# A change to a kernel

A Trainium2 kernel in raw Bass. Each change is traced through the code before it is run; then its result is given, and at the end why.

## The inputs

From the reference program:

~~~python
kernel_name = 'mk_gps_d2_gnn_r8_e9a270'
~~~

The reference program's inputs, by name, type and shape:

~~~text
x: float32 [1250, 512]
src: int32 [21250]
dst: int32 [21250]
L0_gnn_Wl1: float32 [512, 512]
L0_gnn_bl1: float32 [512]
L0_gnn_Wr1: float32 [512, 512]
L0_gnn_Wl2: float32 [512, 512]
L0_gnn_bl2: float32 [512]
L0_gnn_Wr2: float32 [512, 512]
L0_mix_Wq: float32 [512, 512]
L0_mix_Wk: float32 [512, 512]
L0_mix_Wv: float32 [512, 512]
L0_mix_W1: float32 [512, 512]
L0_mix_W2: float32 [512, 512]
L0_ffn_Wg: float32 [512, 8]
L0_ffn_bg: float32 [8]
L0_ffn_W1: float32 [8, 512, 256]
L0_ffn_b1: float32 [8, 256]
L0_ffn_W2: float32 [8, 256, 512]
L0_ffn_b2: float32 [8, 512]
L1_gnn_W1: float32 [512, 1024]
L1_gnn_b1: float32 [1024]
L1_gnn_W2: float32 [1024, 512]
L1_gnn_b2: float32 [512]
L1_mix_W_qk: float32 [1024, 512]
L1_ffn_ln_g: float32 [512]
L1_ffn_ln_b: float32 [512]
L1_ffn_Wq: float32 [512, 512]
L1_ffn_Wk: float32 [512, 512]
L1_ffn_Wv: float32 [512, 512]
L1_ffn_Wo: float32 [512, 512]
L1_ffn_qn_g: float32 [64]
L1_ffn_kn_g: float32 [64]
L1_ffn_gate_W: float32 [512, 8]
L1_ffn_gate_b: float32 [8]
L1_ffn_W1: float32 [8, 512, 256]
L1_ffn_b1: float32 [8, 256]
L1_ffn_W2: float32 [8, 256, 512]
L1_ffn_b2: float32 [8, 512]
~~~

## The kernel

This version passes the check below. Parts that the changes do not touch are left out, as marked.

~~~python
from contextlib import ExitStack
import concourse.bass as bass
from concourse import mybir
F32 = mybir.dt.float32
F32R = mybir.dt.float32r
BF16 = mybir.dt.bfloat16
F16 = mybir.dt.float16
I32 = mybir.dt.int32
ALU = mybir.AluOpType
ACT = mybir.ActivationFunctionType
AX_X = mybir.AxisListType.X
N = 1250
D = 512
TILE = 125
NT = N // TILE
FB = D // 128
CH = [(0, 500), (500, 500), (1000, 250)]
E = 8
HID = 256
HEADS, DH = 8, 64
# ... lines 21 to 24 left out
LASTWIN = N - WIN
# ... lines 26 to 29 left out
def build(nc, x, src, dst, L0_gnn_Wl1, L0_gnn_bl1, L0_gnn_Wr1, L0_gnn_Wl2, L0_gnn_bl2, L0_gnn_Wr2,
# ... lines 31 to 37 left out
    with ctx:
        def at(name, shape, dt, offset):
            return nc.alloc_sbuf_tensor_at(name, shape, dt, offset=offset)
# ... lines 41 to 59 left out
        SLOT = 20480
        S = [A0 + 50016 + SLOT * k for k in range(6)]
        WA0 = S[5] + SLOT
        WB0 = WA0 + 16384
        M0 = WB0 + 16384
        CNTB = at("CNTB", [128, N], F32, M0)
        ident = at("ident", [128, 128], F32, M0 + 5024)
        identb = at("identb", [128, 128], BF16, M0 + 5536)
        causal = at("causal", [125, 125], BF16, M0 + 5792)
        m = M0 + 6048
        LNS = [at(f"LNS{r}", [125, 16], F32, m + 64 * r) for r in range(2)]
# ... lines 71 to 79 left out
        xnT = Pair("xnT", [128, FB, N], S[2], SLOT)
# ... lines 81 to 93 left out
        WA = Pair("WA", [128, FB, D], WA0)
        WB = Pair("WB", [128, FB, D], WB0)
        ctxp = Pair("ctx", [128, FB, D], A0)
        kT = [at(f"kT{r}", [128, N], F32, A0 + 16384 + 5024 * r) for r in range(2)]
# ... lines 98 to 103 left out
        AT = at("AT", [125, NT, N], F32R, A0)
        AT32 = at("AT32", [125, NT, N], F32, A0)
# ... lines 106 to 108 left out
        grpI = at("grpI", [GROUPS, N], I32, e0 + 2048)
        srcR = at("srcR", [85, 2, 125], F32, e0 + 7072)
        dstR = at("dstR", [85, 2, 125], F32, e0 + 8096)
        grpR = at("grpR", [GROUPS, N], F32, e0 + 9120)
# ... lines 113 to 120 left out
        iota = at("iota", [125, N], F16, e1)
        iotaw = at("iotaw", [125, WIN], F16, e1 + 2528)
        onesR = at("onesR", [125, 128], F32R, e0 + 2048)
        ohs = [at(f"ohs{r}", [125, N], BF16, e1 + 7808 + 2528 * r) for r in range(NOH)]
# ... lines 125 to 131 left out
        hT = Pair("hT", [128, FB, N], S[4], SLOT)
        inv0 = at("inv0", [128, N], F32, S[4])
        INVB = at("INVB", [128, N], F32, WB0)
        sc = [at(f"sc{r}", [128, 500], F32, WB0 + 5024 + 2016 * r) for r in range(2)]
        xw = [at(f"xw{r}", [125, D], F32, WA0 + 2048 * r) for r in range(WIDE)]
        xnw = [at(f"xnw{r}", [125, D], F32, WA0 + 8192 + 2048 * r) for r in range(2)]
        BIAS = 32
        acc = at("acc", [125, NT, D], F32, S[0])
        hE = [Pair(f"hE{r}", [128, 2, N], S[4 + r], 10016) for r in range(2)]
        W1P = [Pair(f"mW1{r}", [128, FB, HID], (WA0, WB0)[r]) for r in range(2)]
        W2P = [Pair(f"mW2{r}", [128, 2, D], (WA0, WB0)[r] + 8192) for r in range(2)]
# ... lines 143 to 153 left out
        gT = [Pair(f"gT{s}", [E, N], (S[5], A0)[s], 5024) for s in range(2)]
# ... lines 155 to 161 left out
        xq = [at(f"xq{r}", [125, D], F32, S[5] + 16384 + 2048 * r) for r in range(2)]
        q2 = [Pair(f"q2_{r}", [128, FB, QC], S[1] + 8064 * r, 4032) for r in range(2)]
        zT = Pair("zT", [128, FB, N], S[2], SLOT)
        h1T = Pair("h1T", [128, FB, N], S[1], lo_at=S[5])
        y3 = Pair("y3", [125, NT, D], S[4], lo_at=S[0])
        xg = [at(f"xg{r}", [125, D], F32, (S[1], S[1] + 2048, S[1] + 16384, S[1] + 18432)[r]) for r in range(WIDE)]
        xnA = [at(f"xnA{r}", [125, D], F32, S[1] + 4096 + 2048 * r) for r in range(2)]
        xnB = [at(f"xnB{r}", [125, D], F32, S[1] + 8192 + 2048 * r) for r in range(2)]
        b2B = at("b2B", [125, D], F32, S[1] + 12288)
        gt_ = at("gt", [125, D], F32, S[1] + 14336)
        hxT = Pair("hxT", [128, FB, N], S[2], SLOT)
        QA = at("QA", [128, HEADS, N], F32R, A0)
        QA32 = AsF32(QA)
        KA = at("KA", [128, HEADS, N], F32R, S[0])
        KA32 = AsF32(KA)
        KLO = at("KLO", [128, FB, N], F32R, S[4])
        V32 = at("V32", [125, NT, D], F32, S[5])
        V = Pair("V", [125, NT, D], S[2], SLOT)
        sqr = [at(f"sqr{r}", [125, D], F32, A0 + 40000 + 2048 * r) for r in range(2)]
# ... lines 181 to 190 stand in the diff
        negm = at("negm", [125, NT, 2], F32, XA + 9344)
        ones64 = at("ones64", [125, DH], F32, XA + 9440)
        maskall = at("maskall", [125, 125], BF16, XA + 9696)
        OT32 = at("OT32", [128, FB, N], F32, S[5])
        OT = at("OT", [128, FB, 2, N], F32R, A0)
        yT = Pair("yT", [128, FB, N], S[2], SLOT)
        def dram(name, shape):
            return nc.dram_tensor(name, shape, F32, kind="Internal").ap()
        torch_w = {"Wl1": L0_gnn_Wl1, "Wr1": L0_gnn_Wr1, "Wl2": L0_gnn_Wl2, "Wr2": L0_gnn_Wr2,
                   "Wqk0": L1_mix_W_qk[0:D, :], "Wqk1": L1_mix_W_qk[D:2 * D, :]}
        WT = {k: dram("WT_" + k, (D, D)) for k in torch_w}
        xa = dram("x_mixed", (N, D))
        xb = dram("x_r2", (N, D))
        xc = dram("x_one", (N, D))
        xd = dram("x_two", (N, D))
        xe = dram("x_mix1", (N, D))
        xf = dram("x_three", (N, D))
        def sem(name):
            return ctx.enter_context(nc.semaphore(name))
        filled = [sem(f"filled{b}") for b in range(BANKS)]
        drained = [sem(f"drained{b}") for b in range(BANKS)]
        hi_done = sem("hi_done")
        dve_step, act_step, pool_step = sem("dve_step"), sem("act_step"), sem("pool_step")
# ... lines 214 to 238 left out
        moe_in = [sem("moe0_in"), sem("moe1_in")]
        iota_ready = sem("iota_ready")
        wg_hi, wg_ready = sem("wg_hi"), sem("wg_ready")
        lg_less, lg_exp, gate_ready = sem("lg_less"), sem("lg_exp"), sem("gate_ready")
        hid_done, hid_hi, hid_ready = sem("hid_done"), sem("hid_hi"), sem("hid_ready")
        w_in = [[sem(f"w{m + 1}_in{r}") for m in range(2)] for r in range(2)]
        w_hi = [sem(f"w{m + 1}_hi") for m in range(2)]
        w_ready = [sem(f"w{m + 1}_ready") for m in range(2)]
        bias_placed = sem("bias_placed")
        x2_sum, xn2_lo = sem("x2_sum"), sem("xn2_lo")
        k_min, k_exped, k_hi, k_ready, k_used = (sem(n) for n in ("k_min", "k_exped", "k_hi", "k_ready", "k_used"))
        q_min, q_exped, q_hi, q_ready = (sem(n) for n in ("q_min", "q_exped", "q_hi", "q_ready"))
        kacc_done, self_loops = sem("kacc_done"), sem("self_loops")
        xs_whole, xs_scaled, xs_hi, xs_ready = (sem(n) for n in ("xs_whole", "xs_scaled", "xs_hi", "xs_ready"))
        z_hi, z_ready = sem("z_hi"), sem("z_ready")
        h1_hi, h1_ready = sem("h1_hi"), sem("h1_ready")
        y3_hi, y3_ready = sem("y3_hi"), sem("y3_ready")
        b2_in, x3_sum = sem("b2_in"), sem("x3_sum")
        hx_hi, hx_ready = sem("hx_hi"), sem("hx_ready")
        v_hi, v_ready = sem("v_hi"), sem("v_ready")
# ... lines 259 to 264 stand in the diff
        place, uses = {}, [0] * BANKS
        def plan(key, bank_):
            uses[bank_] += 1
            assert key not in place
            place[key] = (bank_, uses[bank_])
        ring_at = [0]
        def plan_ring(keys, ring=tuple(range(BANKS))):
            for key in keys:
                plan(key, ring[ring_at[0] % len(ring)])
                ring_at[0] += 1
        WORK = [("wt", w, ib) for w in ("k", "2") for ib in range(FB)] + [("vec",)]
        WORK += [("mi", b) for b in range(FB)] + [("g", b) for b in range(FB)]
        WORK += [("wt", "q", ib) for ib in range(FB)]
        def work_after(i):
            return WORK[2 * i:2 * i + 2] if i < NT - 1 else WORK[2 * i:]
        for i in range(NT):
            plan_ring([("xt", 0, i)] + work_after(i))
        for b in range(FB + 1):
            if b == 0:
                plan_ring([("k", 0, c) for c in range(3)])
# ... lines 285 to 355 left out
        NQ = N // QC
# ... lines 357 to 369 left out
                plan_ring([("xt", 4, i - 2)])
            if i >= 3:
                plan_ring([("pv", i - 3)])
        HX = [(f, c) for f in range(FB) for c in range(3)]
        PIECES = [(a, i, q) for i in range(NT) for a in range(2) for q in range(i // 4 + 1)]
        def piece_width(i, q):
            return min(4, i + 1 - 4 * q) * TILE
        def pieces_of(i):
            return [("mx", 0, *p) for p in PIECES if p[1] == i]
        def max_work(b):
            return [("mx", b, *p) for p in PIECES] + [("mt", b, c) for c in range(3)]
        for w in ("q", "k"):
            for i in range(NT + 1):
                if i < NT:
                    plan_ring([("p" + w, i)])
                if i >= 1:
                    plan_ring([("t" + w, i - 1)])
                if w == "k" and i >= 3:
                    plan_ring(pieces_of(i - 3))
        plan_ring(pieces_of(NT - 2) + pieces_of(NT - 1) + [("mt", 0, c) for c in range(3)])
# ... lines 390 to 395 stand in the diff
        def valid(c, j):
            o, w = CH[c]
            return (2 * TILE if TILE * j - o >= 2 * TILE else 0), w
        def chunk_after(g):
            if g >= LAG:
                b, c, a, j = STEPS[g - LAG]
                if a == 1 and j == last_key(c):
                    return (b, c)
            return None
        ring_at[0] = 0
        ov_no = [0]
        between = []
        for g in range(len(STEPS) + LAG):
            if g < len(STEPS):
                plan(("sT", g), g % 3)
                if g % PER_PAIR == 0 and STEPS[g][0] + 1 < FB:
                    between = max_work(STEPS[g][0] + 1)
            if g >= LAG:
                b, c, a, j = STEPS[g - LAG]
                if j == 0:
# ... lines 416 to 425 left out
        def bank(key):
            return PS[:, place[key][0], :]
        def completed(eng, key, later=0):
            b, n = place[key]
            eng.wait_ge(filled[b], later + n)
        def carried(eng, key, later=0):
            b, n = place[key]
            eng.wait_ge(drained[b], later + n)
        def drain(ins, key):
            ins.then_inc(drained[place[key][0]], 1)
        def natural(w):
            return w.rearrange("(b p) n -> p b n", p=128)
        def row(v, parts=TILE):
            return v.rearrange("(a n) -> a n", a=1).broadcast_to((parts, v.shape[0]))
# ... lines 440 to 464 left out
        act_his, dve_los = [], []
        block = ctx.enter_context(nc.Block())
        @block.sync
        def _(sp):
# ... lines 469 to 474 left out
            def load_vectors():
# ... lines 476 to 481 left out
                for name, v in (("qn_g", L1_ffn_qn_g), ("kn_g", L1_ffn_kn_g)):
                    for h in range(2):
                        sp.dma_start(vecs[COL[name]:COL[name] + 1, h * DH:(h + 1) * DH],
# ... lines 485 to 513 left out
            for i in range(NT + 1):
# ... lines 515 to 523 left out
                if i >= 1:
                    carried(sp, ("mo", i - 1))
                    sp.dma_start(xav[i - 1], xt_[(i - 1) % 2][:]).then_inc(x_out[(i - 1) % 2], 16)
                    for _, name, ib in torch_after(i - 1):
                        if ib == FB - 1:
                            store_transpose(names.index(name))
# ... lines 530 to 541 left out
            def load_transposed(name):
                n = names.index(name)
# ... lines 544 to 631 left out
            completed(sp, ("sT", 2 * PER_PAIR - 1))
# ... lines 633 to 646 left out
        def _(pool):
            steps = [0]
            def link(ins):
                steps[0] += 1
                ins.then_inc(pool_step, 1)
                pool.wait_ge(pool_step, steps[0])
            link(pool.memset(ident[:], 0.0))
            pool.affine_select(out=ident[:], in_=ident[:], compare_op=ALU.not_equal, fill=1.0, base=0,
# ... lines 655 to 661 left out
            link(pool.tensor_copy(identb[:], ident[:]))
            def rounded(pair):
                was = pair.lo32[:]
                none = zero[0:was.shape[0], 0:1].broadcast_to((was.shape[0], was.shape[1] * was.shape[2]))\
# ... lines 666 to 677 left out
            link(pool.iota(iota[:], pattern=[[1, N]], base=0, channel_multiplier=0,
# ... lines 679 to 693 left out
            def split_gate_weights(s):
                pool.wait_ge(moe_in[s], 48)
                for n, pair in enumerate((WgP[s], b2P[s])):
# ... lines 697 to 727 left out
                    x_plus_acc(0, i + 2)
                pool.wait_ge(ln_hi, NT + i + 1)
                pool.tensor_tensor(xn2.lo[:, i, :], xnm[i % 2][:], xn2.hi32[:, i, :], ALU.subtract)\
                    .then_inc(xn2_lo, 1)
            split("Wqk1")
            pool.wait_ge(xn2_lo, NT)
            completed(pool, ("xt", 2, NT - 1))
            for i in range(NT - WIDE, NT):
                x_stored(pool, ("xm0", i))
            pool.memset(kacc[:], 0.0).then_inc(kacc_done, 1)
            for i in range(NT):
                if i == 1:
                    split("Wqk0")
                carried(pool, ("k2", i))
                pool.wait_ge(kacc_done, i + 1)
                pool.tensor_tensor(kacc[:], kacc[:], kx[i % 3][:], ALU.add).then_inc(kacc_done, 1)
            completed(pool, ("kv", FB - 1))
            for i in range(NT):
                pool.tensor_tensor(xn2.lo32[:, i, :], xn2.hi32[:, i, :], xn2.lo[:, i, :].bitcast(F32), ALU.add)\
# ... lines 747 to 753 stand in the diff
                pool.wait_ge(v_hi, i + 1)
                pool.tensor_tensor(V.lo[:, i, :], V32[:, i, :], V.hi32[:, i, :], ALU.subtract).then_inc(v_ready, 1)
            wo_work = [(part, kb) for kb in range(FB) for part in ("hi", "lo")]
            def split_wo(n):
                part, kb = wo_work[n]
                if part == "hi":
                    pool.wait_ge(wo_in, 16)
                    pool.tensor_tensor(Wo.hi[:, kb, :], Wo.lo32[:, kb, :], zero[:, 0:1].broadcast_to((128, D)),
                                       ALU.add).then_inc(wo_hi, 1)
                else:
                    pool.wait_ge(wo_hi, kb + 1)
                    pool.tensor_tensor(Wo.lo[:, kb, :], Wo.lo32[:, kb, :], Wo.hi32[:, kb, :], ALU.subtract)\
                        .then_inc(wo_ready, 1)
            for g, (b, c, a, j) in enumerate(STEPS):
                carried(pool, ("sT", g))
                off, w = valid(c, j)
                if j == 0:
                    if (b, c) != (0, 0):
                        completed(pool, ("ss", *((b, c - 1) if c else (b - 1, 2))))
                    pool.tensor_tensor(sacc[a][:, 0:w], P[g % NP][:, 0:w], zero[0:TILE, 0:1].broadcast_to((TILE, w)),
                                       ALU.add).then_inc(p_added, 1)
                else:
                    pool.wait_ge(p_added, g)
                    pool.tensor_tensor(sacc[a][:, off:w], sacc[a][:, off:w], P[g % NP][:, off:w], ALU.add)\
# ... lines 778 to 785 left out
        def _(act):
            def hi(key, dst_, src_):
                completed(act, key)
                act_his.append(key)
                act.activation(dst_, src_, ACT.Copy).then_inc(hi_done, 1)
            def ln_sqrt(s, i):
                n = lnno[(s, i)]
                st = LNS[n % 2]
                act.wait_ge(ln_var, n + 1)
                act.activation(st[:, 9:10], st[:, 8:9], ACT.Sqrt).then_inc(ln_std, 1)
# ... lines 796 to 799 left out
            def work_hi(key):
# ... lines 801 to 803 left out
                elif key[0] == "mi":
                    b = key[1]
                    act.wait_ge(mi_sum, b + 1)
                    act.activation(MI.hi[:, b, :], MI.lo32[:, b, :], ACT.Copy).then_inc(mi_hi, 1)
# ... lines 808 to 810 left out
            for i in range(NT + 1):
                if i + 1 < NT:
                    ln_sqrt(0, i + 1)
                if i < NT:
                    act.wait_ge(ln_xnf, i + 1)
                    act.activation(xn.hi[:, i, :], xnf[i % 2][:], ACT.Copy).then_inc(ln_hi, 1)
# ... lines 817 to 820 left out
            def k_exp(b):
# ... lines 822 to 825 left out
                for c, (o, w) in enumerate(CH):
# ... lines 827 to 830 left out
            for b in range(FB + 1):
                if b + 1 < FB:
                    k_exp(b + 1)
                if b < FB:
# ... lines 835 to 842 left out
                    drain(act.activation(c1f[:], bank(("c1", b)), ACT.Copy), ("c1", b))
                    hi(("c1t", b), c1[b % 2].hi[:], bank(("c1t", b)).rearrange("p (c d) -> p c d", c=FB))
                if b > 0:
                    carried(act, ("cx", b - 1))
                    act.activation(ctxp.hi[:, b - 1, :], cxt[:], ACT.Copy).then_inc(cx_hi, 1)
# ... lines 848 to 855 left out
            for i in range(NT):
                if i + 1 < NT:
                    q_exp(i + 1)
                for key in torch_after(i):
                    _, name, ib = key
                    n = names.index(name)
# ... lines 862 to 864 left out
                    drain(act.activation(wout[n % 2][:, ib, :], bank(key), ACT.Copy), key)
# ... lines 866 to 904 left out
            for f in range(FB):
                for c, (o, w) in enumerate(CH):
# ... lines 907 to 911 left out
            for f in range(FB):
                for c, (o, w) in enumerate(CH):
# ... lines 914 to 926 left out
            def acc_starts(s):
                for c, (o, w) in enumerate(CH):
                    hi(("gt", s, c), gT[s].hi[:, o:o + w], bank(("gt", s, c))[0:E, 0:w])
                for i in range(NT):
                    key = ("ac", s, i)
                    completed(act, key)
                    drain(act.activation(acc[:, i, :], bank(key)[0:TILE, :], ACT.Copy), key)
            def hidden(s, e, e_, later, func):
                act.wait_ge(bias_placed, e_ + (E * s + 1))
                for f in range(2):
                    if f == 1 and e == 0:
                        gate_exp(s)
                    for c, (o, w) in enumerate(CH):
# ... lines 940 to 953 left out
            for i in range(NT + 1):
                if i + 1 < NT:
                    ln_sqrt(2, i + 1)
                if i < NT:
                    act.wait_ge(ln_xnf, lnno[(2, i)] + 1)
                    act.activation(xn2.hi[:, i, :], xnm[i % 2][:], ACT.Copy).then_inc(ln_hi, 1)
                if i >= 1:
                    ln_T_hi(2, i - 1, xnT)
            for i in range(NT):
# ... lines 963 to 967 left out
                act.activation(kp[i % 2].hi[:], kx[i % 3][:], ACT.Copy).then_inc(k_hi, 1)
# ... lines 969 to 975 left out
            def q_his(g, f):
                carried(act, ("q2", g, f))
                act.activation(q2[g % 2].hi[:, f, :], q2[g % 2].lo32[:, f, :], ACT.Copy).then_inc(q_hi, 1)
            for g in range(NQ):
# ... lines 980 to 984 left out
                for i in (2 * g, 2 * g + 1):
                    act.wait_ge(xs_scaled, i + 1)
                    act.activation(xn2.hi[:, i, :], xn2.lo32[:, i, :], ACT.Copy).then_inc(xs_hi, 1)
            for n, (f, c) in enumerate(HX):
                o, w = CH[c]
                carried(act, ("z", f, c))
                act.activation(zT.hi[:, f, o:o + w], zT.lo32[:, f, o:o + w], ACT.Copy).then_inc(z_hi, 1)
            x_stored(act, ("xq", NT - 2))
            x_stored(act, ("xq", NT - 1))
            for hf in range(2):
                for f, c in HX:
                    o, w = CH[c]
# ... lines 997 to 1002 left out
                    act.activation(h1T.hi[:, f, o:o + w], h1T.lo32[:, f, o:o + w], ACT.Copy).then_inc(h1_hi, 1)
                for i in range(NT):
                    key = ("yy", hf, i)
                    if hf == 0:
                        completed(act, key)
                        drain(act.activation(y3.lo32[:, i, :], bank(key)[0:TILE, :], ACT.Copy,
                                             scale=dinc[:, i:i + 1]), key)
                    else:
                        carried(act, key)
                        act.activation(y3.hi[:, i, :], y3.lo32[:, i, :], ACT.Copy).then_inc(y3_hi, 1)
            def gained(i):
                key = ("xt", 4, i)
                completed(act, key)
                sl = slice(i * TILE, (i + 1) * TILE)
# ... lines 1017 to 1022 left out
                act.activation(hxT.hi[:, :, sl], hxT.lo32[:, :, sl], ACT.Copy).then_inc(hx_hi, 1)
            def v_out(i):
                completed(act, ("pv", i))
                drain(act.activation(V32[:, i, :], bank(("pv", i))[0:TILE, :], ACT.Copy), ("pv", i))
# ... lines 1027 to 1047 left out
            even, odd = slice(0, HEADS, 2), slice(1, HEADS, 2)
            up, down = slice(0, DH), slice(DH, 2 * DH)
            def transposed(w, i):
                return bank(("t" + w, i))[:, 0:FB * TILE].rearrange("p (b n) -> p b n", b=FB)
            for s, (w, dst_, gain) in enumerate((("q", QA, "qn_g"), ("k", KA, "kn_g"))):
                g_ = ccol[:, COL[gain]:COL[gain] + 1]
                squares(s, w, 0)
                roots(s, 0)
                for i in range(NT):
                    if i + 1 < NT:
                        squares(s, w, i + 1)
                        roots(s, i + 1)
                    key = ("t" + w, i)
                    sl = slice(i * TILE, (i + 1) * TILE)
                    completed(act, key)
                    t_ = transposed(w, i)
                    act.activation(dst_[up, even, sl], t_[up], ACT.Copy, scale=g_[up])
                    act_his.append(key)
                    act.activation(dst_[down, odd, sl], t_[down], ACT.Copy, scale=g_[down]).then_inc(hi_done, 1)
                    if w == "k":
                        act.wait_ge(hi_done, len(act_his))
                        act.activation(KA[down, even, sl], KA32[up, even, sl], ACT.Copy)
                        act.activation(KA[up, odd, sl], KA32[down, odd, sl], ACT.Copy).then_inc(k_twice, 1)
            def used_by_v(eng, g):
                b, c, a, j = STEPS[g]
                if j == last_key(c):
# ... lines 1074 to 1089 stand in the diff
                drain(act.activation(P[g % NP][:, off:w], bank(key)[0:TILE, off:w], ACT.Exp), key)
                carried(act, key)
                if g >= NPT:
                    used_by_v(act, g - NPT)
                act.activation(PT[g % NPT].hi[:, off:w], P[g % NP][:, off:w], ACT.Copy).then_inc(p_hi, 1)
                if (b, c) != (0, 0) and (a, j) == (1, 1):
                    out_hi(3 * b + c - 1)
            out_hi(len(CHUNKS) - 1)
            for f, c in WO:
                o, w = CH[c]
                hi(("wo", f, c), yT.hi[:, f, o:o + w], bank(("wo", f, c))[:, 0:w])
            hiddens(1, ACT.Gelu_apprx_tanh)
        @block.vector
        def _(dve):
            steps = [0]
            def link(ins):
                steps[0] += 1
                ins.then_inc(dve_step, 1)
                dve.wait_ge(dve_step, steps[0])
            def lo(key, dst_, src_, hi_):
                dve_los.append(key)
                dve.wait_ge(hi_done, len(dve_los))
                drain(dve.tensor_tensor(dst_, src_, hi_, ALU.subtract), key)
            def ln_stats(s, i, x_):
                n = lnno[(s, i)]
                st = LNS[n % 2]
                if n >= 2:
                    dve.wait_ge(ln_xnf, n - 1)
                link(dve.bn_stats(st[:, 0:6], x_))
                link(dve.bn_aggr(st[:, 6:8], st[:, 0:6]))
                dve.tensor_scalar(st[:, 8:9], st[:, 7:8], EPS, None, ALU.add).then_inc(ln_var, 1)
            def ln_norm(s, i, x_, xnf_):
                n = lnno[(s, i)]
                st = LNS[n % 2]
                dve.wait_ge(ln_std, n + 1)
                link(dve.reciprocal(st[:, 10:11], st[:, 9:10]))
                dve.tensor_scalar(xnf_, x_, st[:, 6:7], st[:, 10:11], ALU.subtract, ALU.mult).then_inc(ln_xnf, 1)
            def ln_T_lo(s, i, T):
                key = ("xt", s, i)
                sl = slice(i * TILE, (i + 1) * TILE)
                lo(key, T.lo[:, :, sl], bank(key)[:, 0:FB * TILE].rearrange("p (b n) -> p b n", b=FB), T.hi32[:, :, sl])
            def work_lo(key):
# ... lines 1132 to 1138 left out
                elif key[0] == "mi":
# ... lines 1140 to 1143 left out
                    sl = slice(b * 128, (b + 1) * 128)
                    dve.tensor_tensor(MI.lo32[:, b, sl], MI.lo32[:, b, sl], ident[:], ALU.add).then_inc(mi_sum, 1)
# ... lines 1146 to 1168 left out
            def k_maxs(b):
                o_ = 8 * (b % 2)
                for c, (o, w) in enumerate(CH):
# ... lines 1172 to 1214 left out
            def edge_rows():
# ... lines 1216 to 1221 left out
                for a in range(2):
                    dve.tensor_scalar(gD[:, a * GROUPS:(a + 1) * GROUPS], ident[0:GROUPS, 0:GROUPS], gst[:, a:a + 1],
                                      None, ALU.mult).then_inc(idx_f, 1)
            def edge_windows():
# ... lines 1226 to 1248 left out
                dve.tensor_tensor(rel[:].rearrange("p (g t) -> p g t", g=GROUPS),
                                  wB[:, 0:GROUPS].rearrange("p (g a) -> p g a", a=1).broadcast_to((TILE, GROUPS, GT)),
# ... lines 1251 to 1288 left out
            def add_group(g, half, w):
# ... lines 1290 to 1292 left out
                ps = PS[0:TILE, 3 * half:3 * half + 3, :].rearrange("p b (j w) -> p (b j) w", w=WIN)[:, 0:NT, :]
# ... lines 1294 to 1307 left out
            with dve.Else():
# ... lines 1309 to 1324 left out
                dve.tensor_copy(AT32[:, :, LASTWIN:N],
                                PS[0:TILE, 0:3, :].rearrange("p b (j w) -> p (b j) w", w=WIN)[:, 0:NT, :])\
                    .then_inc(all_taken, 1)
            for c, (o, w) in enumerate(CH):
# ... lines 1329 to 1348 left out
            for f in range(FB):
                for c, (o, w) in enumerate(CH):
# ... lines 1351 to 1385 left out
            def over(a):
                return a.rearrange("p (t a) -> p t a", a=1).broadcast_to((TILE, NT, E))
            def logits_less_max(s):
                bias_to_place(s, 0, 0)
                bias_to_place(s, 1, 1)
                for c, (o, w) in enumerate(CH):
# ... lines 1392 to 1397 left out
                bg_ = bgB[s][:].rearrange("p (a e) -> p a e", a=1).broadcast_to((TILE, NT, E))
# ... lines 1399 to 1407 left out
            def gate_transposed(s):
                for c, (o, w) in enumerate(CH):
# ... lines 1410 to 1415 left out
            def hidden_parts(s, e, e_, later):
                h = hE[e % 2]
                for n, (f, c) in enumerate([(f, c) for f in range(2) for c in range(3)]):
                    o, w = CH[c]
# ... lines 1420 to 1449 left out
            io_ = iota8[:].rearrange("p (a e) -> p a e", a=1).broadcast_to((TILE, NT, E))
# ... lines 1451 to 1477 left out
            with dve.If(fit == 1):
                for j in range(NT):
                    sl = slice(j * TILE, (j + 1) * TILE)
                    ins = dve.tensor_tensor(AT[:, j, sl], AT[:, j, sl].bitcast(F32), ident[0:TILE, 0:TILE], ALU.add)
                ins.then_inc(self_loops, 1)
            with dve.Else():
                for j in range(NT):
                    sl = slice(j * TILE, (j + 1) * TILE)
                    ins = dve.tensor_tensor(AT32[:, j, sl], AT32[:, j, sl], ident[0:TILE, 0:TILE], ALU.add)
# ... lines 1487 to 1552 left out
            for n, (f, c) in enumerate(HX):
                o, w = CH[c]
# ... lines 1555 to 1560 left out
            for hf in range(2):
                for n, (f, c) in enumerate(HX):
                    o, w = CH[c]
# ... lines 1564 to 1577 left out
            def hx_lo(i):
                sl = slice(i * TILE, (i + 1) * TILE)
# ... lines 1580 to 1607 left out
            def unit_sums(s, i):
# ... lines 1609 to 1614 left out
                dve.tensor_scalar(cols[0:TILE, c:c + 8], cols[0:TILE, c:c + 8], 1e-12, (1.0, 1.0 / DH)[s], ALU.add,
                                  ALU.mult).then_inc(unit_sum, 1)
            def unit_norm(s, w, i):
# ... lines 1618 to 1624 left out
                    completed(dve, ("tq", NT - 2 + i))
                drain(dve.tensor_tensor(unit[i % 2][:].rearrange("p (h d) -> p h d", h=HEADS),
                                        bank(("p" + w, i))[0:TILE, :].rearrange("p (h d) -> p h d", h=HEADS),
                                        r.rearrange("p (h a) -> p h a", a=1).broadcast_to((TILE, HEADS, DH)),
                                        ALU.mult), ("p" + w, i))
            def max_part(key):
                b = key[1]
                if key[0] == "mx":
                    _, b, a, i, q = key
                    completed(dve, key)
                    ins = dve.tensor_reduce(chmax[:, a, i, q:q + 1], bank(key)[0:TILE, 0:piece_width(i, q)], AX_X,
                                            ALU.max)
                    drain(ins, key)
                    if key == ("mx", b, *PIECES[-1]):
                        carried(dve, key)
                        if b > 0:
                            completed(dve, ("mt", b - 1, 2))
                        dve.tensor_reduce(negm[:].rearrange("p t a -> p a t"), chmax[:], AX_X, ALU.max,
                                          negate=True).then_inc(max_found, 1)
                else:
# ... lines 1645 to 1653 stand in the diff
            dve.memset(chmax[:], -3e38).then_inc(att_ready, 1)
            for s, (w, gain) in enumerate((("q", "qn_g"), ("k", "kn_g"))):
                g_ = ccol[:, COL[gain]:COL[gain] + 1]
                unit_sums(s, 0)
                unit_norm(s, w, 0)
                for i in range(NT):
                    if i + 1 < NT:
                        unit_sums(s, i + 1)
                        unit_norm(s, w, i + 1)
                    key = ("t" + w, i)
                    sl = slice(i * TILE, (i + 1) * TILE)
                    t_ = bank(key)[:, 0:FB * TILE].rearrange("p (b n) -> p b n", b=FB)
                    dve_los.append(key)
                    dve.wait_ge(hi_done, len(dve_los))
                    if w == "q":
                        outs = (QA[down, even, sl], QA[up, odd, sl])
                        ins = (QA32[up, even, sl], QA32[down, odd, sl])
                    else:
                        outs = (KLO[up, :, sl], KLO[down, :, sl])
                        ins = (KA32[up, even, sl], KA32[down, odd, sl])
                    for a in range(2):
                        half = (up, down)[a]
                        last = dve.scalar_tensor_tensor(out=outs[a], in0=t_[half], scalar=g_[half], in1=ins[a],
                                                        op0=ALU.mult, op1=ALU.subtract)
                    drain(last, key)
                    if w == "k" and i >= 2:
                        dve.wait_ge(att_ready, 1)
                        for key in pieces_of(i - 2):
                            max_part(key)
            def out_lo(n):
                b, c = n // 3, n % 3
                o, w = CH[c]
                dve.wait_ge(ot_hi, n + 1)
                dve.tensor_tensor(OT[:, b, 1, o:o + w], OT32[:, b, o:o + w], OT[:, b, 0, o:o + w].bitcast(F32),
                                  ALU.subtract).then_inc(ot_ready, 1)
            def chunk_out(b, c):
                o, w = CH[c]
                completed(dve, ("ss", b, c))
                if (b, c) == (0, 0):
                    dve.wait_ge(v_ready, NT)
                drain(dve.reciprocal(OT32[:, b, o:o + w], bank(("ss", b, c))[:, 0:w]), ("ss", b, c))
                carried(dve, ("ss", b, c))
                for a, half in enumerate((up, down)):
                    key = ("ov", b, c, a)
                    completed(dve, key)
                    drain(dve.tensor_tensor(OT32[half, b, o:o + w], OT32[half, b, o:o + w], bank(key)[half, 0:w],
                                            ALU.mult), key)
                carried(dve, ("ov", b, c, 0))
                carried(dve, ("ov", b, c, 1))
                dve.memset(cols[:, 36:37], 0.0).then_inc(ot_whole, 1)
# ... lines 1704 to 1715 stand in the diff
            for g, (b, c, a, j) in enumerate(STEPS):
                off, w = valid(c, j)
                if g % PER_PAIR == 0 and b + 1 < FB:
                    between = max_work(b + 1)
                if asked:
                    max_part(asked.pop())
                if between and not chunk_after(g - 1):
                    asked.append(between.pop(0))
                dve.wait_ge(p_hi, g + 1)
                dve.tensor_tensor(PT[g % NPT].lo[:, off:w], P[g % NP][:, off:w], PT[g % NPT].hi32[:, off:w],
                                  ALU.subtract).then_inc(p_ready, 1)
                if (b, c) != (0, 0) and (a, j) == (1, 2):
                    out_lo(3 * b + c - 1)
                if chunk_after(g):
                    chunk_out(*chunk_after(g))
            chunk_out(FB - 1, 2)
            out_lo(3 * FB - 1)
            for f, c in WO:
                o, w = CH[c]
                lo(("wo", f, c), yT.lo[:, f, o:o + w], bank(("wo", f, c))[:, 0:w], yT.hi32[:, f, o:o + w])
# ... lines 1736 to 1742 left out
        def _(pe):
# ... lines 1744 to 1756 left out
            al = slice(None)
            def blk(b, w=128):
                return slice(b * w, (b + 1) * w)
            def product(key, out_, pairs):
                for n, (l, r) in enumerate(pairs):
                    ins = mm3(out_, l, r, n == 0, n == len(pairs) - 1)
                done(ins, key)
            def ln_T(s, i, xnf_):
                pe.wait_ge(ln_xnf, lnno[(s, i)] + 1)
                o = opened(("xt", s, i))
                for b in range(FB):
                    ins = pe.transpose(o[:, blk(b, TILE)], xnf_[:, blk(b)], ident[0:TILE, 0:TILE])
# ... lines 1769 to 1772 left out
            def w_block_T(w, raw_, ib):
                o = opened(("wt", w, ib))
                for ob in range(FB):
                    ins = pe.transpose(o[:, blk(ob)], raw_[:, ob, blk(ib)], ident[:])
                done(ins, ("wt", w, ib))
            def work(key):
# ... lines 1779 to 1784 left out
                elif key[0] == "vec":
                    pe.wait_ge(vecs_in, 16 * 10)
                    done(pe.transpose(opened(key)[:, 0:54], vecs[:], ident[0:54, 0:54]), key)
# ... lines 1788 to 1809 left out
            def k_block(b):
                for c, (o, w) in enumerate(CH):
                    product(("k", b, c), opened(("k", b, c))[:, 0:w],
                            [(of(WA, al, kb, blk(b)), of(xnT, al, kb, slice(o, o + w))) for kb in range(FB)])
            k_block(0)
            for b in range(FB + 1):
                if b + 1 < FB:
                    k_block(b + 1)
                if b < FB:
                    for c in range(3):
                        carried(pe, ("k", b, c))
                    for q in range(3):
                        o = opened(("kt", b, q))
                        for t in range(min(4, NT - 4 * q)):
                            ins = pe.transpose(o[0:TILE, blk(t)], kT[b % 2][:, blk(4 * q + t, TILE)], ident[:])
# ... lines 1825 to 1832 left out
                    for cb in range(FB):
                        ins = pe.transpose(o[:, blk(cb)], c1f[:, blk(cb)], ident[:])
# ... lines 1835 to 1839 left out
            def edge_columns():
# ... lines 1841 to 1843 left out
                for a, rows in enumerate((srcR, dstR)):
                    for h in range(2):
                        ins = pe.transpose(o[0:TILE, 170 * a + 85 * h:170 * a + 85 * h + 85], rows[:, h, :], ident[0:85, 0:85])
# ... lines 1847 to 1854 left out
            for i in range(NT):
                if i + 1 < NT:
                    q_tile(i + 1)
                for _, name, ib in torch_after(i):
                    n = names.index(name)
# ... lines 1860 to 1864 left out
                for b in range(FB):
                    ins = pe.transpose(o[:, blk(b, TILE)], qe[i % 2][:, blk(b)], ident[0:TILE, 0:TILE])
# ... lines 1867 to 1880 left out
            def tile_counts(half, os, od, first, last):
                for j in range(NT):
                    o_ = PS[0:TILE, 3 * half + j // 4, blk(j % 4)]
# ... lines 1884 to 1886 left out
            def in_degrees(counts, ones):
                for c, (o_, w_) in enumerate(CH):
# ... lines 1889 to 1892 left out
            def group_counts(g, half):
                pe.wait_ge(window_free, g + 1)
                pe.wait_ge(dst_ready, g + 1)
                for t in range(GT):
                    pe.wait_ge(src_ready, g * GT + (t + 1))
                    tile_counts(half, ohs[(half * GT + t) % NOH], ohd[half][:, t, :], t == 0, t == GT - 1)\
# ... lines 1899 to 1923 left out
            for i in range(NT):
                ins = pe.transpose(o[0:TILE, i:i + 1], CNTB[0:1, blk(i, TILE)], ident[0:1, 0:1])
# ... lines 1926 to 1931 left out
            for f in range(FB):
                for c, (o, w) in enumerate(CH):
                    product(("r1", f, c), opened(("r1", f, c))[:, 0:w],
                            [(of(WB, al, kb, blk(f)), of(xnT, al, kb, slice(o, o + w))) for kb in range(FB)])
            def counts_moving(key, p, f, c, fast_):
                o, w = CH[c]
# ... lines 1938 to 1990 left out
            def gate_logits(s, T):
                pe.wait_ge(wg_ready, 2 * s + 1)
                for c, (o, w) in enumerate(CH):
                    key = ("lt", s, c)
                    product(key, opened(key)[0:E, 0:w],
                            [(of(WgP[s], al, kb, al), of(T, al, kb, slice(o, o + w))) for kb in range(FB)])
# ... lines 1997 to 2000 left out
                for i in range(NT):
                    ins = pe.transpose(o[0:TILE, E * i:E * i + E], gT[s].lo32[:, blk(i, TILE)], ident[0:E, 0:E])
                done(ins, ("lg", s))
                hidden_products(s, 0, 0, 0, T, (1,))
            def gates_and_biases(s):
                pe.wait_ge(gate_ready, s + 1)
                for q, (o_, w_) in enumerate(CH):
                    o = opened(("gt", s, q))
                    for t in range(w_ // TILE):
                        ins = pe.transpose(o[0:E, blk(t, TILE)], gate[:, o_ // TILE + t, :], ident[0:TILE, 0:TILE])
# ... lines 2011 to 2017 left out
            def hidden_products(s, e, e_, later, T, halves=(0, 1)):
                pe.wait_ge(w_ready[0], e_ + (E * s + 1))
                w1 = W1P[1 - e % 2]
                for f in halves:
                    for c, (o, w) in enumerate(CH):
                        key = ("hd", s, e, f, c)
                        product(key, opened(key, later)[:, 0:w],
                                [(of(w1, al, kb, blk(f)), of(T, al, kb, slice(o, o + w))) for kb in range(FB)])
# ... lines 2026 to 2103 left out
            for hf in range(2):
                unit_split(pe, "gW1" + "ab"[hf])
                for f, c in HX:
                    o, w = CH[c]
                    product(("h1", hf, f, c), opened(("h1", hf, f, c))[:, 0:w],
                            [(of(WB, al, kb, blk(f)), of(zT, al, kb, slice(o, o + w))) for kb in range(FB)])
# ... lines 2110 to 2128 left out
            def scores_for_max(key):
                if key[0] == "mx":
# ... lines 2131 to 2136 left out
                    ins = pe.matmul(o[:, 0:even_w], QA[:, h, blk(i, TILE)], KA[:, h, 500 * q:500 * q + even_w],
# ... lines 2138 to 2141 left out
                else:
                    _, b, c = key
                    o_, w_ = CH[c]
                    pe.wait_ge(max_found, b + 1)
                    o = opened(key)
                    for t in range(w_ // TILE):
                        ins = pe.transpose(o[0:2, blk(t, TILE)], negm[:, o_ // TILE + t, :], ident[0:TILE, 0:TILE])
                    done(ins, key)
            pe.wait_ge(hx_ready, NT)
            for w, unit_, W in (("q", "aWq", WA), ("k", "aWk", WB)):
                unit_split(pe, unit_)
                for i in range(NT + 1):
                    if i < NT:
                        product(("p" + w, i), opened(("p" + w, i))[0:TILE, :],
                                [(of(hxT, al, kb, blk(i, TILE)), of(W, al, kb, al)) for kb in range(FB)])
                    if i >= 1:
                        key = ("t" + w, i - 1)
                        carried(pe, ("p" + w, i - 1))
                        o = opened(key)
                        for b in range(FB):
                            ins = pe.transpose(o[:, blk(b, TILE)], unit[(i - 1) % 2][:, blk(b)], ident[0:TILE, 0:TILE])
                        done(ins, key)
                    if w == "k" and i >= 3:
                        carried(pe, ("tq", NT - 1))
                        pe.wait_ge(k_twice, i - 1)
                        for key in pieces_of(i - 3):
# ... lines 2168 to 2184 stand in the diff
                    ins = pe.matmul(o[:, d:d + TILE], causal[:], identb[0:TILE, 0:TILE], start=False, stop=True)
                done(ins, key)
            def product_with_v(g):
                b, c, a, j = STEPS[g]
                off, w = valid(c, j)
                key = ("ov", b, c, a)
                pe.wait_ge(p_ready, g + 1)
                pe.wait_ge(v_ready, j + 1)
                o = opened(key) if j == 0 else bank(key)
                ins = mm3(o[:, off:w], of(V, al, j, blk(b)), of(PT[g % NPT], al, slice(off, w)), j == 0,
                          j == last_key(c))
                if j < last_key(c):
                    ins.then_inc(pt_used, 1)
                    return
                done(ins, key)
                if a == 0:
                    return
                pe.wait_ge(p_added, g + 1)
                o = opened(("ss", b, c))
                for a_ in range(2):
                    ins = pe.matmul(o[DH * a_:DH * a_ + DH, 0:w], ones64[:], sacc[a_][:, 0:w], start=True, stop=True)
                done(ins, ("ss", b, c))
            pe.wait_ge(k_twice, NT)
            carried(pe, ("tk", NT - 1))
# ... lines 2209 to 2214 stand in the diff
                    for c_ in range(3):
                        carried(pe, ("mt", b, c_))
                    if b + 1 < FB:
                        between = max_work(b + 1)
                scores(g)
                if g >= LAG:
                    product_with_v(g - LAG)
                if between and not chunk_after(g - 1):
                    scores_for_max(between.pop(0))
            for g in range(len(STEPS) - LAG, len(STEPS)):
                product_with_v(g)
            pe.wait_ge(wo_ready, FB)
            for f, c in WO:
                o, w = CH[c]
                if f == 0:
                    pe.wait_ge(ot_ready, 3 * FB - 2 + c)
                product(("wo", f, c), opened(("wo", f, c))[:, 0:w],
                        [(of(Wo, al, kb, blk(f)), (OT[:, kb, 0, o:o + w], OT[:, kb, 1, o:o + w])) for kb in range(FB)])
            for f, c in HX:
                carried(pe, ("wo", f, c))
# ... lines 2235 to 2239 left out
        assert act_his == dve_los
# ... lines 2241 to 2245 left out
def kernel(**inputs):
# ... lines 2247 to 2256 left out
    args.append(nc.dram_tensor("out_0_dram", (N, D), _mybir.dt.float32, kind="ExternalOutput").ap())
# ... lines 2258 to 2260 left out
~~~

## The check

Each version is built for the chip and then run in the instruction-level simulator with its race detector on. The run must end, and the outputs must be finite and agree with the reference within bounds. A version can fail by a data race, a semaphore race, a deadlock, NaN or inf, wrong values, a read of memory that it has not written, or a refusal by the build. The simulator fills memory that was never written with NaN and refuses most reads of bytes that still belong to an earlier tile. The race detector takes semaphore waits and drains, with what follows from them, as order. Queue order serves between TensorE's matmuls and transposes, except in the row-tile case below; on another engine it does not order a compute instruction's write after an earlier compute instruction's read, whatever the distance. It also counts as data races, when nothing orders them, two engines on one PSUM bank and 32-partition quadrant, reads included; two matmuls from different row tiles of one tiling mode into one bank and quadrant; and two Pool instructions in which different Q7 cores both read or both write the same 16 partitions, the cores being counted from each operand's start partition. A wait on an engine's compute instruction covers its earlier compute instructions. Most reads of SBUF or PSUM bytes last written under another tensor's name are refused, padding included.

## Change 1, to the kernel above

~~~diff
--- before.py
+++ after.py
@@ -181,10 +181,11 @@
         unit = [at(f"unit{r}", [125, D], F32, A0 + 44096 + 2048 * r) for r in range(2)]
         XA, XB = A0 + 40000, WB0
         sel = at("sel", [128, 2, 128], F32R, XA)
-        rowmax = at("rowmax", [128, N], F32R, M0)
+        rowmax = [at(f"rowmax{r}", [128, N], F32R, (M0, WA0 + 10048)[r]) for r in range(2)]
         sacc = [at(f"sacc{a}", [125, 500], F32, XA + 1024 + 2016 * a) for a in range(2)]
-        NP, NPT = 8, 4
+        NP, NPT = 3, 4
         P = [at(f"P{r}", [125, 500], F32, WA0 + 2016 * r) for r in range(NP)]
+        QZ = [at(f"QZ{r}", [128, 2, 500], F32R, (XA + 5056, WA0 + 6048)[r]) for r in range(2)]
         Wo = Pair("Wo", [128, FB, D], S[0])
         PT = [Pair(f"PT{r}", [125, 500], XB + 4032 * r, 2016) for r in range(NPT)]
         chmax = at("chmax", [125, 2, NT, 3], F32, XA + 9088)
@@ -259,6 +260,7 @@
         squared, unit_sum, unit_root, unit_done = (sem(n) for n in ("squared", "unit_sum", "unit_root", "unit_done"))
         k_twice = sem("k_twice")
         att_ready, max_found = sem("att_ready"), sem("max_found")
+        qz_zero, qz_ready = sem("qz_zero"), sem("qz_ready")
         p_hi, p_ready, p_added, pt_used = sem("p_hi"), sem("p_ready"), sem("p_added"), sem("pt_used")
         wo_in, wo_hi, wo_ready = sem("wo_in"), sem("wo_hi"), sem("wo_ready")
         ot_whole, ot_hi, ot_ready = sem("ot_whole"), sem("ot_hi"), sem("ot_ready")
@@ -390,6 +392,8 @@
         STEPS = [(b, c, a, j) for b in range(FB) for c in range(3) for a in range(2)
                  for j in range((CH[c][0] + CH[c][1]) // TILE)]
         PER_PAIR = len(STEPS) // FB
+        CHUNKS = [(b, c) for b in range(FB) for c in range(3)]
+        OPENS = [g for g, st in enumerate(STEPS) if st[2] == 0 and st[3] == 0]
         LAG = 3
         def last_key(c):
             return (CH[c][0] + CH[c][1]) // TILE - 1
@@ -747,7 +751,13 @@
                     .then_inc(xs_whole, 1)
             for name in ("gW1a", "gW2a", "gW1b", "gW2b", "aWv", "aWq", "aWk"):
                 split(name)
-            completed(pool, ("pk", NT - 1))
+            completed(pool, ("tk", NT - 1))
+            for r in range(2):
+                link(pool.memset(QZ[r][DH:128, 0, :].bitcast(F32), 0.0))
+                link(pool.memset(QZ[r][0:DH, 1, :].bitcast(F32), 0.0))
+            link(pool.memset(rowmax[0][:].bitcast(F32), 0.0))
+            pool.memset(rowmax[1][:].bitcast(F32), 0.0).then_inc(qz_zero, 1)
+            pool.wait_ge(qz_zero, 1)
             none = zero[0:TILE, 0:1].broadcast_to((TILE, D))
             for i in range(NT):
                 pool.tensor_tensor(V.hi[:, i, :], V32[:, i, :], none, ALU.add).then_inc(v_hi, 1)
@@ -1074,16 +1084,28 @@
                     completed(eng, ("ov", b, c, a))
                 else:
                     eng.wait_ge(pt_used, sum(st[3] < last_key(st[1]) for st in STEPS[:g + 1]))
-            CHUNKS = [(b, c) for b in range(FB) for c in range(3)]
             def out_hi(n):
                 b, c = CHUNKS[n]
                 o, w = CH[c]
                 act.wait_ge(ot_whole, n + 1)
                 act.activation(OT[:, b, 0, o:o + w], OT32[:, b, o:o + w], ACT.Copy).then_inc(ot_hi, 1)
+            def q_alone(n):
+                b, c = CHUNKS[n]
+                o, w = CH[c]
+                if n >= 2:
+                    completed(act, ("sT", OPENS[n - 1] - 1))
+                for a, half in enumerate((up, down)):
+                    ins = act.activation(QZ[n % 2][half, a, 0:w], QA32[half, 2 * b + a, o:o + w], ACT.Copy)
+                ins.then_inc(qz_ready, 1)
+            completed(act, ("tk", NT - 1))
+            act.wait_ge(hi_done, len(act_his))
+            q_alone(0)
             for g, (b, c, a, j) in enumerate(STEPS):
                 key = ("sT", g)
                 off, w = valid(c, j)
                 completed(act, key)
+                if g in OPENS and OPENS.index(g) + 1 < len(OPENS):
+                    q_alone(OPENS.index(g) + 1)
                 if g >= NP:
                     act.wait_ge(p_ready, g - NP + 1)
                     act.wait_ge(p_added, g - NP + 1)
@@ -1645,9 +1667,8 @@
                     _, b, c = key
                     o, w = CH[c]
                     completed(dve, key)
-                    rows_ = slice(32 * b, 32 * b + 2)
                     dve.wait_ge(max_found, b + 1)
-                    drain(dve.tensor_copy(rowmax[rows_, o:o + w], bank(key)[0:2, 0:w]), key)
+                    drain(dve.tensor_copy(rowmax[b % 2][0:2, o:o + w], bank(key)[0:2, 0:w]), key)
             even, odd = slice(0, HEADS, 2), slice(1, HEADS, 2)
             up, down = slice(0, DH), slice(DH, 2 * DH)
             completed(dve, ("a3", NT - 1))
@@ -1704,12 +1725,8 @@
             completed(dve, ("tk", NT - 1))
             dve.memset(ones64[:], 1.0)
             dve.memset(maskall[:], -1e30)
-            for b in range(FB):
-                rows_ = slice(32 * b, 32 * b + 2)
-                ins = dve.tensor_copy(sel[rows_, :, :],
-                                      ident[rows_, 32 * b:32 * b + 2].rearrange("p (a n) -> p a n", n=1)
-                                      .broadcast_to((2, 2, 128)))
-            ins.then_inc(att_ready, 1)
+            dve.tensor_copy(sel[:], ident[:, 0:2].rearrange("p (a n) -> p a n", n=1).broadcast_to((128, 2, 128)))                .then_inc(att_ready, 1)
+            dve.wait_ge(qz_zero, 1)
             for key in pieces_of(NT - 2) + pieces_of(NT - 1) + [("mt", 0, c) for c in range(3)]:
                 max_part(key)
             between, asked = [], []
@@ -2168,17 +2185,18 @@
                             scores_for_max(key)
             def scores(g):
                 b, c, a, j = STEPS[g]
-                h, hi_rows = 2 * b + a, slice(DH * a, DH * a + DH)
+                h = 2 * b + a
                 q0 = CH[c][0]
                 off, w = valid(c, j)
                 key = ("sT", g)
                 o = opened(key)[0:TILE]
                 qs = slice(q0 + off, q0 + w)
                 pe.matmul(o[:, off:w], KA[:, h, blk(j, TILE)], QA[:, h, qs], start=True, stop=False)
-                pe.matmul(o[:, off:w], KLO[hi_rows, b, blk(j, TILE)], QA[hi_rows, h, qs], start=False, stop=False)
+                n = CHUNKS.index((b, c))
+                pe.wait_ge(qz_ready, n + 1)
+                pe.matmul(o[:, off:w], KLO[:, b, blk(j, TILE)], QZ[n % 2][:, a, off:w], start=False, stop=False)
                 d = TILE * j - q0
-                rows_ = slice(32 * b, 32 * b + 2)
-                ins = pe.matmul(o[:, off:w], sel[rows_, a, 0:TILE], rowmax[rows_, qs], start=False, stop=d < 0)
+                ins = pe.matmul(o[:, off:w], sel[:, a, 0:TILE], rowmax[b % 2][:, qs], start=False, stop=d < 0)
                 if d >= 0:
                     if d > off:
                         pe.matmul(o[:, off:d], maskall[:], identb[0:TILE, 0:TILE], start=False, stop=False)
@@ -2209,6 +2227,7 @@
             for key in pieces_of(NT - 2) + pieces_of(NT - 1) + [("mt", 0, c) for c in range(3)]:
                 scores_for_max(key)
             pe.wait_ge(att_ready, 2)
+            pe.wait_ge(qz_zero, 1)
             between = []
             for g, (b, c, a, j) in enumerate(STEPS):
                 if g % PER_PAIR == 0:
~~~

### Trace

1. The hunks, in order.
- Layout: `rowmax` becomes two tensors at `M0` and `WA0 + 10048`; `NP` goes from 8 to 3; `QZ` is new, two F32R tensors [128, 2, 500] at `XA + 5056` and `WA0 + 6048`.
- Semaphores `qz_zero` and `qz_ready` are new.
- `CHUNKS` moves up and `OPENS` is new.
- Pool: its wait moves from `("pk", NT - 1)` to `("tk", NT - 1)`; six memsets on `QZ` and `rowmax` follow, then an increment of `qz_zero`.
- ACT: `q_alone(n)` copies Q halves into `QZ[n % 2]` and increments `qz_ready`.
- DVE: `max_part` writes `rowmax[b % 2][0:2]`; `sel` is filled on 128 partitions; there is a wait on `qz_zero`.
- PE: the low and row-max matmuls of `scores` contract over 128 rows, with waits on `qz_ready` and `qz_zero`.

2. Do the new tensors overlap live ones? `P` takes WA0..WA0+6048. `QZ[1]` is 2·500·4 = 4000 bytes and ends at WA0+10048. `rowmax[1]` is 5000 bytes and ends at WA0+15048, below WB0 = WA0+16384. `sacc` ends at XA+1024+2016+2000 = XA+5040, below XA+5056, where `QZ[0]` starts; `QZ[0]` ends at XA+9056, below `chmax` at XA+9088. `rowmax[0]` ends at M0+5000, below `ident` at M0+5024. In space nothing collides inside the attention phase.

3. Is the older data under these bytes finished with? `QZ[0]` lies on `unit` (A0+44096 to A0+48192). `unit` is last read by the transposes of `("tk", NT - 1)`, and Pool and ACT both wait for that key. `WA` is read by the `pq` products, which PE issues before `tk`. A wait on a PE instruction covers its earlier ones. `CNTB` at M0 was read long before, by work that precedes the DVE normalisation feeding `tk`. `sel` at XA lies on `sqr`, whose DVE reads precede `unit_sum`, the ACT roots, `unit_norm` and `tk`; DVE waits for `tk` before writing `sel`. Closed.

4. Can moving Pool's wait from `pk` to `tk` create a cycle? The `tk` transposes need `unit` from DVE and ACT, not `V`. `v_ready` is needed only by `product_with_v` and `chunk_out`, which come after `tk`. No cycle.

5. Do the Pool memsets conflict across Q7 cores? The first starts at partition 64, so core 0 serves 64–79, while a full-height instruction gives those to core 4. The Trainium skill's GPSIMD page says consecutive Pool instructions are no barrier between cores. Each of the first five memsets goes through `link`, which waits on `pool_step`. The sixth is waited for by `pool.wait_ge(qz_zero, 1)`. The earlier `split("aWk")` is ordered through `unit_split(pe, ...)`, the products and `tk`. Closed.

6. Are all bytes of `QZ` written before PE reads them? Pool zeroes `[64:128, 0]` and `[0:64, 1]`; `q_alone` writes `[0:64, 0, 0:w]` and `[64:128, 1, 0:w]`. The halves are disjoint, so ACT needs no wait on `qz_zero`. PE waits for both `qz_zero` and `qz_ready >= n + 1`. For w = 250 the read is `off:w`, inside the copied width.

7. Are the values right? The `q` loop writes the high part of even heads in `QA[up, even]` and of odd heads in `QA[down, odd]`. `q_alone` reads `QA32[up, 2b]` and `QA32[down, 2b+1]`, thus high parts. `KLO[up, b]` holds the K low part of head 2b and `KLO[down, b]` that of 2b+1. The zero half of `QZ` removes the other head. Moving columns `off:w` match `qs = q0+off : q0+w`. `act.wait_ge(hi_done, len(act_his))` orders ACT's read after its own writes.

8. `sel` row r, column group a is `ident[r, a]`: 1 at (0,0) and (1,1), else 0. `rowmax` rows 2 to 127 are zeroed, so the product adds row a of the negated maxima. The DVE write of rows 0–1 follows `dve.wait_ge(qz_zero, 1)`. Rows 2–127 hold zeros rather than NaN in both buffers.

9. Is `rowmax[b % 2]` reused too early? DVE writes `("mt", b+1)` during pair b, into the buffer read in pair b-1. It first waits for the `mt` transpose, which PE issued after every score of pair b-1. For pair 2, buffer 0 was read in pair 0. PE reads after `carried(pe, ("mt", b, c_))`. Ordered.

10. Is `QZ` reused too early? For n = 2, `completed(act, ("sT", OPENS[1] - 1))` is the last score of chunk 0, which used buffer 0. First trip: `q_alone(0)` before the loop, then `q_alone(1)` after score 0 completes. Middle and last: at `g = OPENS[n]`, `q_alone(n+1)` waits for score g-1, already finished. PE needs `qz_ready >= n+2` only at the next chunk, so the handshake always moves. The last chunk makes no further call because of the `len(OPENS)` test.

11. Does `OT`, placed on `QA`, spoil Q? Chunk (b, c) of `OT` occupies heads 2b and 2b+1 at the same columns. It is written after `ot_whole` for that chunk, while `q_alone` reads the following chunk. Disjoint.

12. Does `NP = 3` race? At g ≥ 3 ACT waits for `p_ready >= g - 2` and `p_added >= g - 2`, so DVE and Pool have finished step g-3. ACT's own read of that slot precedes `p_hi`, which DVE waited for. Ordered.

13. Does `NP = 3` deadlock? Take a chunk starting at g0. Pool's step g0 waits for `ss` of the previous chunk. PE issues that in `product_with_v(g0 - 1)`, at trip g0+2, after `scores(g0+2)`. That score needs bank use g0-1 drained, which needs only older P slots. ACT reaches g0+2 needing `p_added >= g0`, that is step g0-1, which Pool finishes first. Only ACT step g0+3 needs Pool's step g0, and by then `ss` can run. Three slots suffice with LAG = 3.

14. The pair boundary: PE at G waits for the last `mt` drain. DVE can pop it by step G, before waiting for `p_hi` of G; this rests on ACT step G-1 and Pool step G-4 only. `out_hi` at (1,1) is at g0+5 or later, after `chunk_out` at g0+2. The trip at which Pool calls `split_wo` is left out; its wait on `wo_in` presumably depends on score 2·44-1 = 87, and the printed lines do not settle that slack.

15. Operand legality: matmul widths are 250 or 500, within one bank, and K is 128 rather than a 64-row slice or a 2-row slice at 32b, so the low and row-max matmuls no longer use other row tiles. The zeros are written through `.bitcast(F32)` of the same tensor, so the name stays; the Trainium skill does not say whether the builder demands an F32R-typed writer, and zero needs no rounding.

16. No fault is established. The riskiest access is ACT's write of `P[g % 3]` at chunk starts, closed by `ss` being issued at trip g0+2 before step g0+3 needs it. The residual risks are the unseen `split_wo` schedule and the F32R zero fill. The forecast is a pass.

Verdict before the run: it passes the check (chance of passing: 80 in 100).

### Result

The version passed the check. It also gave the right result on a Trainium2 chip.

## Why change 1 passed

A near version failed with a data race:

~~~text
RaceCondition: Single-core race (core 0)
WRITE(QZ0_290) without proper synchronization with prior op READ(unit0_280) which is PE instruction #7154, but this WRITE is only synchronized with PE instructions through #7152.
Prior Instruction I-16681 :  PE Matmult out=[dt.float32@PS_set+2173:[[4096, 128], [1, 125]]] in=[dt.float32@ident_50_set:[[128, 125], [1, 125]], dt.float32@unit0_280_set+128:[[512, 125], [1, 128]]] start_tensor_calc=True stop_tensor_calc=True is_transpose=True tile_size=(128, 128) tile_position=(0, 0) 
Current Instruction I-1083 :  PL Memset wait:S[filled3]>=71 out=[dt.float32@QZ0_290_set+64000:[[1000, 64], [1, 500]]] mode=Const constant=0  update:S[pool_step]++1
~~~

From that version to this one:

~~~diff
--- before.py
+++ after.py
@@ -752,5 +752,5 @@
             for name in ("gW1a", "gW2a", "gW1b", "gW2b", "aWv", "aWq", "aWk"):
                 split(name)
-            completed(pool, ("pk", NT - 1))
+            completed(pool, ("tk", NT - 1))
             for r in range(2):
                 link(pool.memset(QZ[r][DH:128, 0, :].bitcast(F32), 0.0))
@@ -1098,5 +1098,5 @@
                     ins = act.activation(QZ[n % 2][half, a, 0:w], QA32[half, 2 * b + a, o:o + w], ACT.Copy)
                 ins.then_inc(qz_ready, 1)
-            completed(act, ("pk", NT - 1))
+            completed(act, ("tk", NT - 1))
             act.wait_ge(hi_done, len(act_his))
             q_alone(0)
~~~

The place most likely to break is `QZ[0]`, which starts at `XA + 5056` = A0+45056 and ends at A0+49056, while `unit0` and `unit1` fill A0+44096 to A0+48192. The last readers of `unit` are PE's transposes for `("tk", i - 1)`, which read `unit[(i - 1) % 2]`. PE issues the last two groups of those, `("tk", NT - 2)` and `("tk", NT - 1)`, after the product `("pk", NT - 1)`, so a Pool wait for `pk` leaves them unordered against its write to `QZ[0]`.

In the passing version Pool runs `completed(pool, ("tk", NT - 1))` before `pool.memset(QZ[r][DH:128, 0, :].bitcast(F32), 0.0)`, and ACT runs `completed(act, ("tk", NT - 1))` before `q_alone(0)`. A wait on an engine's compute instruction covers its earlier compute instructions (the check's rule), so every transpose out of `unit` is covered.

The near version waited for `("pk", NT - 1)` at both places. Its message names the result: the Pool memset I-1083, with only `filled3 >= 71`, writes `QZ0_290` while PE's I-16681, a transpose reading `unit0_280`, is #7154 and the wait reaches only #7152. The memset writes from partition 64 and the transpose reads partitions 0 to 124, so they share partitions 64 to 124. The changed ACT wait has no such gap: ACT already ran `completed(act, key)` for every `("tk", i)` in its loop over `k`, before `q_alone(0)`, so the Pool line is the one that matters.

The trace in hindsight. The forecast was right. Step 3 decided it: it places `QZ[0]` on `unit` and closes with the `tk` waits of Pool and ACT; Pool's is the one whose absence raced in the near version. Step 14 is right where it says "`out_hi` at (1,1) is at g0+5 or later, after `chunk_out` at g0+2": chunk c = 0 has 4 keys per head, so (1,1) is g0+5 there and later in the longer chunks. Tested against the code, the trace's sizes hold: `QZ[1]` ends at WA0+10048, `rowmax[1]` at WA0+15048, `sacc` at XA+5040. Step 14's "2·44-1 = 87" also holds: 2·(4+8+10) = 44. Step 14 guessed at the left-out `split_wo` trigger, and step 15 left the F32R zero fill open; the pass settles both for this check.

To carry over. When a new buffer is laid over an old one by offset, find the last instruction that reads the old bytes and check that each engine's first write waits for that instruction, not for an earlier one on the same engine.
